# A change to a kernel

A Trainium2 kernel in Tile for eight cores. Each change is traced through the code before it is run; then its result is given, and at the end why.

## The inputs

From the reference program:

~~~python
kernel_name = 'mk_flamingo_gated_d2_seqx_r8_54fc59'
~~~

The reference program's inputs, by name, type and shape, before any split over the cores:

~~~text
x: bfloat16 [8, 128, 256]
fside_S2_0: bfloat16 [128]
ctx_2048: bfloat16 [8, 128, 256]
mask_Bx1x2048_fk1: bfloat16 [8, 1, 256]
g_xattn: bfloat16 [2]
g_ffn: bfloat16 [2]
L0_xattn_k: bfloat16 [16, 256]
L0_ffn_kernel: bfloat16 [256, 256]
L0_ffn_bias: bfloat16 [256]
L1_xattn_Wq: bfloat16 [128, 128]
L1_xattn_bq: bfloat16 [128]
L1_xattn_Wk: bfloat16 [128, 128]
L1_xattn_bk: bfloat16 [128]
L1_xattn_Wv: bfloat16 [128, 128]
L1_xattn_bv: bfloat16 [128]
L1_ffn_gate_w: bfloat16 [8, 256]
L1_ffn_w_gate: bfloat16 [8, 256, 176]
L1_ffn_w_up: bfloat16 [8, 256, 176]
L1_ffn_w_down: bfloat16 [8, 176, 256]
L1_ffn_sw_gate: bfloat16 [256, 704]
L1_ffn_sw_up: bfloat16 [256, 704]
L1_ffn_sw_down: bfloat16 [704, 256]
L1_ffn_shared_gate_w: bfloat16 [256, 1]
~~~

## The kernel

This version passes the check below.

~~~python
import numpy as np
import ml_dtypes
import concourse.bass as bass
from concourse import mybir
BF = mybir.dt.bfloat16
F16 = mybir.dt.float16
F32 = mybir.dt.float32
I8 = mybir.dt.int8
ALU = mybir.AluOpType
ACT = mybir.ActivationFunctionType
AX = mybir.AxisListType
P = 128
D = 256
NH0, HD0 = 16, 8
NH1 = 16
NE, FI, FS = 8, 176, 704
OFF = 1536.0
EPS = 1e-5
def input_shard_spec():
    b = ("core_a", "core_b", "hbm")
    return {
        "x": (b, None, None),
        "ctx_2048": (b, None, None),
        "mask_Bx1x2048_fk1": (b, None, None),
    }
def _const_table():
    c = {}
    p = np.arange(P)
    c["exp"] = (p[:, None] % 32 == np.arange(256)[None, :] // 8).astype(float)
    c["tri"] = (p[:, None] + p[None, :] >= 127).astype(float)
    c["ex2"] = (p[:, None] % 16 == np.arange(P)[None, :] // 8).astype(float)
    c["m16"] = (p[:, None] // 16 == np.arange(8)[None, :]).astype(float)
    z = np.zeros((P, 240))
    for hh in range(2):
        for i in range(8):
            for j in range(8):
                z[hh * 64 + i * 8 + j, 112 + hh * 8 + j] = 1.0
    c["sel"] = z
    c["blk"] = (p[:, None] // 8 == p[None, :] // 8).astype(float)
    c["hm"] = ((p[:, None] // 8) % 4 == np.arange(4)[None, :]).astype(float)
    c["ones"] = np.ones((P, P))
    c["zero"] = np.zeros((P, P))
    off, o, cols = {}, 0, []
    for k, v in c.items():
        off[k] = (o, v.shape[1])
        o += v.shape[1]
        cols.append(v)
    return np.concatenate(cols, 1).astype(ml_dtypes.bfloat16), off
def kernel(tc, ins, outs):
    nc = tc.nc
    table, off = _const_table()
    cdram = nc.inline_tensor(table)
    with tc.sbuf_pool(name="work", bufs=1) as wp:
        def st(shape, dt, name, **kw):
            return wp.tile(shape, dt, name=name, **kw)
        every = st([P, 8, D], BF, "every")
        mine = st([P, D], BF, "mine")
        with tc.manual_schedule():
            _body(tc, nc, ins, st, off, cdram, mine)
        ov = outs[0][:, :, :].rearrange("r p f -> p r f")
        parts = [slice(n, n + 32) for n in range(0, P, 32)]
        with tc.collective(replica_groups=[list(range(8))], shared_outs=[every[:]], sems=len(parts)) as cc:
            for n, hf in enumerate(parts):
                cc.remote_dma_broadcast_einops(every[hf], mine[hf], remote_sem=cc.sems[n], repeat="R p f -> S p R f")
            for n, hf in enumerate(parts):
                cc.wait_inc(cc.sems[n], 16, acquire=[every[hf]])
        for hf in parts:
            nc.sync.dma_start(out=ov[hf], in_=every[hf])
def _body(tc, nc, ins, st, off, cdram, mine):
    V_, S_, G_, T_, SY = nc.vector, nc.scalar, nc.gpsimd, nc.tensor, nc.sync
    x_sb = st([P, D], BF, "x_sb")
    c_sb = st([P, D], BF, "c_sb")
    NC1 = off["sel"][0]
    cst = st([P, NC1], BF, "cst")
    cs2 = st([P, off["zero"][0] - NC1], BF, "cs2")
    T_sb = st([P, NH0, D], BF, "T_sb")
    skip = st([P, 1], BF, "skip")
    gts = st([P, 4], BF, "gts")
    kd = ins["L0_xattn_k"][:, :]
    kscr = nc.dram_tensor("kscr", [8, 384], BF)
    kern = st([P, 2, D], BF, "kern")
    b0 = st([P, D], BF, "b0")
    b0c = st([P, 2], BF, "b0c")
    wqkv = st([P, 3, P], BF, "wqkv")
    bqk = st([P, 2], BF, "bqk")
    bv = st([1, P], BF, "bv")
    ms16 = st([P, 2], BF, "ms16")
    mrow = st([1, D], BF, "mrow")
    gw = st([9, D], BF, "gw")
    wg = st([P, NE, 2, FI], BF, "wg")
    wu = st([P, NE, 2, FI], BF, "wu")
    sg = st([P, 2, FS], BF, "sg")
    su = st([P, 2, FS], BF, "su")
    wd = st([P, 11, D], BF, "wd")
    sd = st([P, 6, D], BF, "sd")
    gx, gf, bb, mk = ins["g_xattn"][:], ins["g_ffn"][:], ins["L0_ffn_bias"][:], ins["mask_Bx1x2048_fk1"][0, 0, :]
    def C(k):
        o, n = off[k]
        return cst[:, o : o + n] if o < NC1 else cs2[:, o - NC1 : o - NC1 + n]
    def load_T(h, src, base, step):
        SY.dma_start(out=T_sb[:, h : h + 4, :], in_=bass.AP(tensor=src.tensor, offset=base, ap=[[1, P], [step, 4], [1, D]]))
    SY.dma_start(out=x_sb[:], in_=ins["x"][0, :, :])
    S_.dma_start(out=c_sb[:], in_=ins["ctx_2048"][0, :, :])
    ks = kscr[:, :]
    SY.dma_start(out=b0[:], in_=bass.AP(tensor=bb.tensor, offset=0, ap=[[0, P], [1, D]]))
    load_T(4, kd, 4 * D - 127, D)
    SY.dma_start(out=cst[:], in_=cdram[:, 0:NC1])
    load_T(8, kd, 8 * D - 127, D)
    SY.dma_start(
        out=bass.AP(tensor=ks.tensor, offset=P, ap=[[4 * 384, 2], [384, 4], [1, D]]),
        in_=bass.AP(tensor=kd.tensor, offset=0, ap=[[12 * D, 2], [D, 4], [1, D]]))
    SY.dma_start(out=kscr[:, 0:P], in_=cdram[0:8, off["zero"][0] : off["zero"][0] + P])
    SY.dma_start(out=kern[:], in_=ins["L0_ffn_kernel"][:, :].rearrange("(c p) f -> p c f", p=P))
    SY.dma_start(out=cs2[:], in_=cdram[:, NC1 : off["zero"][0]])
    SY.dma_start(out=b0c[:], in_=bass.AP(tensor=bb.tensor, offset=0, ap=[[1, P], [P, 2]]))
    load_T(12, ks, 4 * 384 + 1, 384)
    load_T(0, ks, 1, 384)
    for n, k in enumerate(["L1_xattn_Wq", "L1_xattn_Wk", "L1_xattn_Wv"]):
        SY.dma_start(out=wqkv[:, n, :], in_=ins[k][:, :])
    SY.dma_start(out=bqk[:, 0:1], in_=ins["L1_xattn_bq"][:].rearrange("(p o) -> p o", o=1))
    SY.dma_start(out=bqk[:, 1:2], in_=ins["L1_xattn_bk"][:].rearrange("(p o) -> p o", o=1))
    SY.dma_start(out=ms16[:], in_=bass.AP(tensor=mk.tensor, offset=mk.offset, ap=[[1, P], [P, 2]]))
    SY.dma_start(out=bv[:], in_=ins["L1_xattn_bv"][:].rearrange("(o p) -> o p", o=1))
    SY.dma_start(out=gw[0:8, :], in_=ins["L1_ffn_gate_w"][:, :])
    SY.dma_start(out=gw[8:9, :], in_=ins["L1_ffn_shared_gate_w"][:, :].rearrange("d o -> o d"))
    SY.dma_start(out=mrow[:], in_=ins["mask_Bx1x2048_fk1"][0, :, :])
    for w, k in ((wg, "L1_ffn_w_gate"), (wu, "L1_ffn_w_up")):
        SY.dma_start(out=w[:].rearrange("p e c i -> p e (c i)"), in_=ins[k][:, :, :].rearrange("e (p c) i -> p e (c i)", c=2))
    SY.dma_start(out=sg[:], in_=ins["L1_ffn_sw_gate"][:, :].rearrange("(p c) i -> p c i", c=2))
    SY.dma_start(out=su[:], in_=ins["L1_ffn_sw_up"][:, :].rearrange("(p c) i -> p c i", c=2))
    SY.dma_start(out=sd[:, 0:5, :], in_=ins["L1_ffn_sw_down"][0 : 5 * P, :].rearrange("(c p) h -> p c h", p=P))
    SY.dma_start(out=sd[64:P, 5, :], in_=ins["L1_ffn_sw_down"][5 * P : FS, :])
    SY.dma_start(
        out=wd[:], in_=ins["L1_ffn_w_down"][:, :, :].rearrange("e i h -> (e i) h").rearrange("(c p) h -> p c h", p=P)
    )
    nhalf = st([P, 1], F32, "nhalf")
    V_.memset(nhalf[:], -0.5)
    warm = st([P, 1], F32, "warm")
    S_.preload_act_table_set("natural_log_exp_and_others")
    eps = st([P, 1], F32, "eps")
    V_.memset(eps[:], EPS)
    ident = st([P, P], BF, "ident")
    identf = st([P, P], F32, "identf")
    zz = st([P, 2 * D], BF, "zz")
    V_.memset(zz[:], 0.0)
    G_.memset(ident[:], 1.0)
    G_.affine_select(
        out=ident[:], in_=ident[:], pattern=[[-1, P]], compare_op=ALU.is_equal, fill=0.0, base=0, channel_multiplier=1)
    G_.dma_start(out=skip[:], in_=ins["fside_S2_0"][:].rearrange("(p o) -> p o", o=1))
    G_.dma_start(out=gts[:, 0:2], in_=bass.AP(tensor=gx.tensor, offset=0, ap=[[0, P], [1, 2]]))
    G_.dma_start(out=gts[:, 2:4], in_=bass.AP(tensor=gf.tensor, offset=0, ap=[[0, P], [1, 2]]))
    V_.tensor_copy(out=identf[:], in_=ident[:])
    ident = ident[:]
    dcol = st([1, 8, 10], BF, "dcol")
    V_.memset(dcol[:], 0.0)
    V_.memset(dcol[:, :, 8:9], 1.0)
    magic = st([P, 1], F32, "magic")
    V_.memset(magic[:], 1.0)
    row = st([1, 3, P], F16, "row")
    V_.memset(row[:, 0, :], 1.0)
    V_.memset(row[:, 1:3, :], -OFF)
    def chunks(ap):
        return ap.rearrange("p (c m) -> p c m", c=2)
    def pow_rstd(var, rs, scale, nm):
        ve = st([P, 1], F32, "ve" + nm)
        G_.tensor_scalar(out=ve[:], in0=var, scalar1=scale, scalar2=EPS, op0=ALU.mult, op1=ALU.add)
        G_.tensor_tensor(out=rs[:], in0=ve[:], in1=nhalf[:], op=ALU.pow)
    def act_rstd(ss, rs):
        S_.activation(out=rs[:], in_=ss[:], func=ACT.Ln, scale=1.0 / D, bias=eps[:])
        S_.activation(out=rs[:], in_=rs[:], func=ACT.Exp, scale=-0.5)
    with (
        tc.psum_pool(name="ps_t", bufs=1) as ps_t,
        tc.psum_pool(name="ps_y", bufs=2) as ps_y,
        tc.psum_pool(name="ps_w", bufs=2) as ps_w,
    ):
        spare = ps_t.tile([P, 2 * D], F32, name="spare", tag="d")
        def busy(n):
            for _ in range(n):
                T_.matmul(spare[:], zz[:, 0:P], zz[:], start=True, stop=True)
        busy(6)
        s6 = st([P, 6], F32, "s6")
        mv = st([P, 2], F32, "mv")
        V_.bn_stats(out=s6[:], in_=x_sb[:])
        V_.bn_aggr(out=mv[:], in_=s6[:])
        v = st([P, 2, P], F32, "v")
        V_.tensor_scalar(out=v[:], in0=chunks(x_sb[:])[:, :, ::-1], scalar1=mv[:, 0:1], scalar2=None, op0=ALU.subtract)
        am = st([P, 4], F32, "am")
        ami = st([P, 4], F32, "ami")
        V_.tensor_reduce(out=am[:, 2:3], in_=b0[:], axis=AX.X, op=ALU.max, apply_absolute_value=True)
        V_.tensor_scalar(out=am[:, 2:3], in0=am[:, 2:3], scalar1=1.0 / 127.0, scalar2=1e-35, op0=ALU.mult, op1=ALU.max)
        V_.reciprocal(out=ami[:, 2:3], in_=am[:, 2:3])
        r0 = st([P, 1], F32, "r0")
        sr = st([P, 1], F32, "sr")
        pow_rstd(mv[:, 1:2], r0, 1.0, "0")
        vc = st([P, 2, P], F32, "vc")
        vx = st([P, 2, P], F16, "vx")
        G_.tensor_tensor(out=vc[:], in0=v[:][:, :, ::-1], in1=chunks(c_sb[:]), op=ALU.mult)
        G_.tensor_tensor(out=sr[:], in0=skip[:], in1=r0[:], op=ALU.mult)
        G_.tensor_scalar(out=vx[:], in0=vc[:], scalar1=0.0, scalar2=sr[:], op0=ALU.add, op1=ALU.mult)
        gt = st([P, 4], F32, "gt")
        cT_ps = ps_t.tile([P, 2, P], BF, name="cT_ps", tag="a")
        cT = st([P, 2, P], BF, "cT")
        cr = st([P, 2, P], BF, "cr")
        S_.copy(out=cr[:], in_=chunks(c_sb[:])[:, :, ::-1])
        for c in range(2):
            T_.transpose(cT_ps[:, c, :], cr[:, c, :], ident)
        S_.copy(out=cT[:], in_=cT_ps[:])
        vT_ps = ps_t.tile([P, 2, P], F32, name="vT_ps", tag="b")
        for c in range(2):
            T_.transpose(vT_ps[:, c, :], v[:, c, :], identf[:])
        vT2 = spare[:, 0:D].rearrange("p (c a d) -> p c a d", c=2, a=4)
        for c in range(2):
            T_.transpose(spare[:, c * P : (c + 1) * P], v[:, c, :], identf[:])
        vTs = st([P, 2, 64], F32, "vTs")
        vTv = vTs[:].rearrange("p c (a d) -> p c a d", a=2)
        ex2 = st([P, P], F32, "ex2")
        rm = st([P, 8], F32, "rm")
        rx = st([P, 8], F32, "rx")
        S_.copy(out=ex2[:], in_=C("ex2"))
        S_.copy(out=vTv, in_=vT2[:, :, 0::3, :])
        x1r = st([P, 8, D], F32, "x1r")
        xps = {}
        def expand(t2):
            xps[t2] = xp = ps_w.tile([P, 2, D], F32, name="xp", tag="w")
            for n in range(2):
                eo = off["exp"][0] + n * P
                T_.matmul(xp[:, n, :], cst[16 * t2 : 16 * t2 + 32, eo : eo + P], c_sb[16 * t2 : 16 * t2 + 32, :], start=True, stop=True)
        def evac(t2):
            for n in range(2):
                S_.activation(out=x1r[:, t2 + n, :], in_=xps[t2][:, n, :], func=ACT.Copy, scale=rx[:, t2 + n : t2 + n + 1])
        expand(2)
        kv = st([P, 2, NH0, 8, 8], F16, "kv")
        def mkkv(eng, vT, h0, o, cc=(0, 1)):
            for c in cc:
                eng.tensor_tensor(
                    out=kv[:, c, h0 : h0 + 4, :, :],
                    in0=vT[:, c, o : o + 32].rearrange("p (h i) -> p h i", i=8).unsqueeze(3).to_broadcast([P, 4, 8, 8]),
                    in1=cT[:, c, h0 * 8 : h0 * 8 + 32].rearrange("p (h j) -> p h j", j=8).unsqueeze(2).to_broadcast([P, 4, 8, 8]),
                    op=ALU.mult)
        mkkv(V_, vT_ps, 4, 32, (0,))
        V_.tensor_scalar(out=rm[:], in0=C("m16"), scalar1=r0[:], scalar2=None, op0=ALU.mult)
        mkkv(V_, vT_ps, 4, 32, (1,))
        rx_ps = ps_t.tile([P, 8], F32, name="rx_ps", tag="a")
        T_.matmul(rx_ps[:], ex2[:], rm[:], start=True, stop=True)
        S_.copy(out=rx[:], in_=rx_ps[:])
        evac(2)
        S_.activation(out=gt[:], in_=gts[:], func=ACT.Exp, scale=2.0)
        Tt = st([P, 8, P], BF, "Tt")
        tri = C("tri").unsqueeze(1).to_broadcast([P, 4, P])
        V_.tensor_tensor(out=Tt[:, 0:4, :], in0=T_sb[:, 4:8, 0:P], in1=tri, op=ALU.mult)
        G_.tensor_tensor(out=Tt[:, 4:8, :], in0=T_sb[:, 8:12, 0:P], in1=tri, op=ALU.mult)
        mkkv(V_, vT_ps, 8, 64)
        mkkv(G_, vTs, 12, 32)
        mkkv(G_, vTs, 0, 0)
        yx = st([P, 8, D], F16, "yx")
        def conv(t, y_ps, n):
            for hh in range(2):
                h = 2 * t + hh
                o = y_ps[hh * 64 : hh * 64 + 64, n, :]
                l0 = kv[:, 0, h, :, :].rearrange("p i j -> p (i j)")
                l1 = kv[:, 1, h, :, :].rearrange("p i j -> p (i j)")
                if 4 <= h < 12:
                    tr = Tt[:, h - 4, :]
                    T_.matmul(o[:, 0:P], l0, tr, start=True, stop=False, skip_group_check=True)
                    T_.matmul(o[:, P:D], l0, T_sb[:, h, P:D], start=False, stop=False, skip_group_check=True)
                else:
                    tr = T_sb[:, h, 0:P]
                    T_.matmul(o, l0, T_sb[:, h, :], start=True, stop=False, skip_group_check=True)
                T_.matmul(o[:, P:D], l1, tr, start=False, stop=True, skip_group_check=True)
        def gate(t, y_ps, n):
            V_.tensor_tensor(out=yx[:, t, :], in0=y_ps[:, n, :], in1=x1r[:, t, :], op=ALU.mult)
        acc = ps_t.tile([P, D], F32, name="acc", tag="c")
        def gather(t, first=False, last=False):
            so = off["sel"][0] - NC1
            T_.matmul(acc[:], cs2[:, so + 112 - 16 * t : so + 240 - 16 * t], yx[:, t, :], start=first, stop=last)
        def y_tile():
            return ps_y.tile([P, 2, D], F32, name="y_ps")
        expand(4)
        evac(4)
        S_.activation(out=gt[:], in_=gt[:], func=ACT.Ln, bias=magic[:])
        ya = y_tile()
        conv(2, ya, 0)
        conv(3, ya, 1)
        S_ps = ps_t.tile([P, D], F32, name="S_ps", tag="b")
        T_.matmul(S_ps[:], C("blk"), vx[:].rearrange("p c m -> p (c m)"), start=True, stop=True)
        kT = ps_t.tile([P, 2, D], BF, name="kT", tag="a")
        for f in range(2):
            for c in range(2):
                T_.transpose(kT[:, f, c * P : (c + 1) * P], kern[:, c, f * P : (f + 1) * P], ident)
        yb = y_tile()
        conv(4, yb, 0)
        conv(5, yb, 1)
        expand(6)
        lnb = st([P, 1], F32, "lnb")
        S_.activation(out=lnb[:], in_=am[:, 2:3], func=ACT.Ln)
        evac(6)
        S_.activation(out=gt[:], in_=gt[:], func=ACT.Exp, scale=-1.0)
        z = st([P, D], F16, "z")
        gate(2, ya, 0)
        gate(3, ya, 1)
        V_.tensor_tensor(out=z[:], in0=S_ps[:], in1=c_sb[:], op=ALU.mult)
        gate(4, yb, 0)
        gate(5, yb, 1)
        expand(0)
        evac(0)
        S_.activation(out=gt[:], in_=gt[:], func=ACT.Identity, scale=-2.0, bias=magic[:])
        gather(2, first=True)
        T_.matmul(acc[:], ident, z[:], start=False, stop=False)
        ya = y_tile()
        conv(6, ya, 0)
        conv(7, ya, 1)
        gather(3)
        V_.tensor_reduce(out=am[:, 0:2], in_=kT[:], axis=AX.X, op=ALU.max, apply_absolute_value=True)
        V_.tensor_scalar(out=am[:, 0:2], in0=am[:, 0:2], scalar1=1.0 / 127.0, scalar2=1e-35, op0=ALU.mult, op1=ALU.max)
        V_.reciprocal(out=ami[:, 0:2], in_=am[:, 0:2])
        gate(6, ya, 0)
        gate(7, ya, 1)
        yb = y_tile()
        conv(0, yb, 0)
        conv(1, yb, 1)
        gather(4)
        gather(5)
        gather(6)
        gather(7)
        gate(0, yb, 0)
        gate(1, yb, 1)
        gather(0)
        gather(1, last=True)
        x1 = st([P, D], F32, "x1")
        sm1 = st([P, 1], F32, "sm1")
        nm1 = st([P, 1], F32, "nm1")
        xc = st([P, D + 1], F32, "xc")
        G_.memset(xc[:, D : D + 1], 1e-35)
        qt = st([P, 2, D], I8, "qt")
        for f in range(2):
            S_.activation(out=qt[:, f, :], in_=kT[:, f, :], func=ACT.Copy, scale=ami[:, f : f + 1])
        V_.scalar_tensor_tensor(out=x1[:], in0=acc[:], scalar=gt[:, 0:1], in1=x_sb[:], op0=ALU.mult, op1=ALU.add, accum_out=sm1[:])
        V_.tensor_scalar(out=nm1[:], in0=sm1[:], scalar1=-1.0 / D, scalar2=None, op0=ALU.mult)
        qb = st([P, 2], I8, "qb")
        qbi = st([P, 2], BF, "qbi")
        G_.tensor_scalar(out=qb[:], in0=b0c[:], scalar1=ami[:, 2:3], scalar2=-127.0, op0=ALU.mult, op1=ALU.max)
        G_.tensor_copy(out=qbi[:], in_=qb[:])
        kq = st([P, 2, D], F16, "kq")
        for f in range(2):
            G_.tensor_scalar(out=kq[:, f, :], in0=qt[:, f, :], scalar1=am[:, f : f + 1], scalar2=0.0, op0=ALU.mult, op1=ALU.add)
        wT_ps = ps_w.tile([P, 3, P], BF, name="wT_ps", tag="w")
        for n in range(3):
            T_.transpose(wT_ps[:, n, :], wqkv[:, n, :], ident)
        busy(2)
        wT = st([P, 3, P], BF, "wT")
        S_.copy(out=wT[:], in_=wT_ps[:])
        k_ps = ps_w.tile([P, D], F32, name="k_ps", tag="w")
        T_.matmul(k_ps[:], wT[:, 1, :], c_sb[:], start=True, stop=True)
        busy(2)
        rs1 = st([P, 1], F32, "rs1")
        vs1 = st([P, 1], F32, "vs1")
        sq = st([P, D], F32, "sq")
        S_.activation(out=sq[:], in_=x1[:], func=ACT.Square, bias=nm1[:], accum_out=vs1[:])
        sd1 = st([P, 1], F32, "sd1")
        S_.activation(out=sd1[:], in_=vs1[:], func=ACT.Ln, scale=1.0 / D, bias=eps[:])
        sb1 = st([P, 1], F32, "sb1")
        S_.activation(out=sb1[:], in_=sd1[:], func=ACT.Exp, scale=0.5, bias=lnb[:])
        S_.activation(out=rs1[:], in_=sd1[:], func=ACT.Exp, scale=-0.5)
        xcc = st([P, D], F32, "xcc")
        V_.tensor_scalar(out=xc[:, 0:D], in0=x1[:], scalar1=nm1[:], scalar2=1.0 / 127.0, op0=ALU.add, op1=ALU.mult)
        G_.tensor_scalar(out=xcc[:], in0=x1[:], scalar1=nm1[:], scalar2=1.0, op0=ALU.add, op1=ALU.mult)
        a0 = st([P, 4], F32, "a0")
        V_.tensor_reduce(out=a0[:, 0:1], in_=xc[:], axis=AX.X, op=ALU.max, apply_absolute_value=True)
        V_.reciprocal(out=a0[:, 1:2], in_=a0[:, 0:1])
        hl = st([P, 2], BF, "hl")
        iv = st([P, 1], F32, "iv")
        G_.tensor_tensor(out=iv[:], in0=sb1[:], in1=a0[:, 1:2], op=ALU.mult)
        G_.tensor_copy(out=hl[:, 0:1], in_=iv[:])
        G_.tensor_tensor(out=hl[:, 1:2], in0=iv[:], in1=hl[:, 0:1], op=ALU.subtract)
        G_.tensor_scalar(out=a0[:, 2:3], in0=a0[:, 0:1], scalar1=rs1[:], scalar2=gt[:, 2:3], op0=ALU.mult, op1=ALU.mult)
        b0_ps = ps_w.tile([2, D], F32, name="b0_ps", tag="w")
        for c in range(2):
            T_.matmul(b0_ps[:, c * P : (c + 1) * P], qbi[:, c : c + 1].to_broadcast([P, 2]), ident, start=True, stop=True)
        b0r = st([2, D], BF, "b0r")
        S_.copy(out=b0r[:], in_=b0_ps[:])
        kqp = ps_t.tile([P, 2, D], F32, name="kqp", tag="a")
        for f in range(2):
            for c in range(2):
                T_.matmul(kqp[:, c, f * P : (f + 1) * P], kq[:, f, c * P : (c + 1) * P], ident, start=True, stop=True)
        kqd = st([P, 2, D], F16, "kqd")
        S_.copy(out=kqd[:], in_=kqp[:])
        q0 = st([P, D], F16, "q0")
        V_.tensor_scalar(out=q0[:], in0=xcc[:], scalar1=a0[:, 1:2], scalar2=OFF, op0=ALU.mult, op1=ALU.add)
        qT_ps = ps_t.tile([P, 2, P], F32, name="qT_ps", tag="b")
        qT = st([P, 2, P], BF, "qT")
        T_.matmul(qT_ps[:], row[:, 0, :], row[:, 1:3, :], start=True, stop=False, skip_group_check=True)
        busy(2)
        for c in range(2):
            T_.matmul(qT_ps[:, c, :], q0[:, c * P : (c + 1) * P], ident, start=False, stop=True, skip_group_check=True)
        ivr = st([2, P], BF, "ivr")
        T_.matmul(spare[0:2, 0:P], hl[:], ident, start=True, stop=True)
        S_.copy(out=ivr[:], in_=spare[0:2, 0:P])
        V_.tensor_scalar(out=qT[:], in0=qT_ps[:], scalar1=127.0, scalar2=-127.0, op0=ALU.min, op1=ALU.max)
        y2 = ps_t.tile([P, D], F32, name="y2", tag="c")
        for c in range(2):
            T_.matmul(y2[:], qT[:, c, :], kqd[:, c, :], start=(c == 0), stop=False)
        T_.matmul(y2[:], ivr[:], b0r[:], start=False, stop=True)
        yb16 = st([P, D], BF, "yb16")
        yq = st([P, D], I8, "yq")
        e0 = st([P, 3], F32, "e0")
        V_.tensor_scalar(out=yb16[:], in0=y2[:], scalar1=1.0 / 127.0, scalar2=1e-35, op0=ALU.mult, op1=ALU.max, accum_out=e0[:, 0:1])
        V_.reciprocal(out=e0[:, 1:2], in_=e0[:, 0:1])
        bqkf = st([P, 2], F32, "bqkf")
        hmf = st([P, 2, 4], F32, "hmf")
        ms = st([P, 2], F32, "ms")
        tmr = st([1, D], BF, "tmr")
        negm = st([1, D], BF, "negm")
        V = st([P, 2, NH1, 10], F16, "V")
        G_.tensor_copy(out=ms[:], in_=ms16[:])
        G_.tensor_copy(out=bqkf[:], in_=bqk[:])
        G_.tensor_copy(out=hmf[:, 0, :], in_=C("hm"))
        G_.tensor_scalar(out=hmf[:, 1, :], in0=hmf[:, 0, :], scalar1=bqkf[:, 1:2], scalar2=None, op0=ALU.mult)
        G_.tensor_tensor(out=e0[:, 2:3], in0=e0[:, 0:1], in1=a0[:, 2:3], op=ALU.mult)
        V_.tensor_scalar(out=yq[:], in0=y2[:], scalar1=e0[:, 1:2], scalar2=0.0, op0=ALU.mult, op1=ALU.max)
        x2 = st([P, D], F32, "x2")
        s62 = st([P, 6], F32, "s62")
        mv2 = st([P, 2], F32, "mv2")
        nm2 = mv2[:, 0:1]
        V_.scalar_tensor_tensor(out=x2[:], in0=yq[:], scalar=e0[:, 2:3], in1=x1[:], op0=ALU.mult, op1=ALU.add)
        V_.bn_stats(out=s62[:], in_=x2[:])
        V_.bn_aggr(out=mv2[:], in_=s62[:])
        ones = C("ones")
        v_ps = ps_w.tile([P, 2, P], F32, name="v_ps", tag="w")
        for c in range(2):
            T_.matmul(v_ps[:, c, :], c_sb[:, c * P : (c + 1) * P], wT[:, 2, :], start=True, stop=False)
            T_.matmul(v_ps[:, c, :], ones[0:1, :], bv[:], start=False, stop=True)
        km = st([P, 4, D], F16, "km")
        for j in range(4):
            S_.activation(out=km[:, j, :], in_=k_ps[:], func=ACT.Identity, scale=hmf[:, 0, j : j + 1], bias=hmf[:, 1, j : j + 1])
        for c in range(2):
            S_.activation(
                out=V[:, c, :, 0:8], in_=v_ps[:, c, :].rearrange("p (h d) -> p h d", d=8), func=ACT.Copy, scale=ms[:, c : c + 1])
            G_.tensor_copy(out=V[:, c, :, 8:9], in_=ms[:, c : c + 1].unsqueeze(2).to_broadcast([P, NH1, 1]))
        busy(8)
        gT_ps = ps_w.tile([P, 2, 10], BF, name="gT_ps", tag="w")
        for c in range(2):
            T_.transpose(gT_ps[:, c, 0:9], gw[:, c::2], ident[0:9, 0:9])
        busy(3)
        n2 = st([P, D], F16, "n2")
        rs2 = st([P, 1], F32, "rs2")
        wqr = st([P, P], F16, "wqr")
        gwT = st([P, 2, 9], BF, "gwT")
        S_.activation(out=rs2[:], in_=mv2[:, 1:2], func=ACT.Ln, bias=eps[:])
        S_.activation(out=rs2[:], in_=rs2[:], func=ACT.Exp, scale=-0.5)
        V_.tensor_scalar(out=n2[:], in0=x2[:], scalar1=nm2, scalar2=None, op0=ALU.subtract)
        S_.copy(out=gwT[:], in_=gT_ps[:, :, 0:9])
        G_.tensor_scalar(out=tmr[:], in0=mrow[:], scalar1=-1e38, scalar2=1e38, op0=ALU.mult, op1=ALU.add)
        G_.tensor_scalar(out=tmr[:], in0=tmr[:], scalar1=1.0, scalar2=1e-30, op0=ALU.mult, op1=ALU.add)
        G_.tensor_scalar(out=negm[:], in0=mrow[:], scalar1=-1.0, scalar2=1e6 * np.sqrt(8.0), op0=ALU.add, op1=ALU.mult)
        V_.tensor_scalar(out=wqr[:], in0=wT[:, 0, :], scalar1=rs2[:], scalar2=None, op0=ALU.mult)
        q_ps = [ps_t.tile([P, P], F32, name="q_ps" + g, tag=g) for g in "bc"]
        q = st([P, D], F16, "q")
        for t in range(2):
            T_.matmul(q_ps[t][:], wqr[:], n2[:, t * P : (t + 1) * P], start=True, stop=True)
        V_.tensor_scalar(out=q[:, 0:P], in0=q_ps[0][:], scalar1=bqkf[:, 0:1], scalar2=None, op0=ALU.add)
        S_.activation(out=q[:, P:D], in_=q_ps[1][:], func=ACT.Identity, bias=bqkf[:, 0:1])
        busy(2)
    isq = 1.0 / np.sqrt(8.0)
    with (
        tc.psum_pool(name="ps_s", bufs=3, reuse_waits="tile") as ps_s,
        tc.psum_pool(name="ps_o", bufs=1, reuse_waits="tile") as ps_o,
        tc.sbuf_pool(name="pp", bufs=3) as pp,
    ):
        o_ps = [ps_o.tile([P, 2 * D], F32, name=f"o_ps{g}") for g in range(2)]
        ov = [o[:, 0:160].rearrange("p (t h e) -> p t h e", t=2, h=8) for o in o_ps]
        on = st([P, 2, NH1, 8], F16, "on")
        den = st([P, 2, NH1], F32, "den")
        NG = 8
        sps, pes = {}, {}
        def init(banks=(0, 1)):
            for g in banks:
                T_.matmul(o_ps[g][:], zz[:, 0:P], zz[:], start=True, stop=False, skip_group_check=True)
                for t in range(2):
                    T_.matmul(
                        ov[g][:, t, :, :], tmr[:, t * P : (t + 1) * P], dcol[:], start=False, stop=False, skip_group_check=True)
        def scores(k):
            j, gg = k // 2, k % 2
            s_ps = sps[k] = ps_s.tile([P, 2, 2, D], F32, name="s_ps")
            for c in range(2):
                for g2 in range(2):
                    r = 32 * (2 * gg + g2)
                    T_.matmul(s_ps[:, g2, c, :], km[r : r + 32, j, c * P : (c + 1) * P], q[r : r + 32, :], start=True, stop=True)
        def expo(k):
            pe = pes[k] = pp.tile([P, 2, 2, D], BF, name="pe")
            S_.activation(out=pe[:], in_=sps[k][:], func=ACT.Exp, scale=isq)
        def pv(k):
            j, gg = k // 2, k % 2
            for g2 in range(2):
                h = 4 * (2 * gg + g2) + j
                for t in range(2):
                    for c in range(2):
                        T_.matmul(
                            ov[gg][:, t, 4 * g2 + j, 0:9], pes[k][:, g2, c, t * P : (t + 1) * P], V[:, c, h, 0:9],
                            start=False, stop=(c == 1), skip_group_check=True)
        def norm(g, sl):
            n = len(range(*sl.indices(8)))
            hd = slice(8 * g + sl.start, 8 * g + sl.stop, sl.step)
            V_.reciprocal(out=den[:, :, hd], in_=ov[g][:, :, sl, 8:9].rearrange("p t h o -> p t (h o)"))
            V_.tensor_tensor(
                out=on[:, :, hd, :], in0=ov[g][:, :, sl, 0:8], in1=den[:, :, hd].unsqueeze(3).to_broadcast([P, 2, n, 8]), op=ALU.mult)
        def hs(k):
            return k % 2, slice(k // 2, k // 2 + 5, 4)
        qa = st([P, 2], F32, "qa")
        qk = st([P, 1], BF, "qk")
        bd = st([1, 1], F32, "bd")
        flag = st([1, 1], mybir.dt.int32, "flag")
        V_.tensor_reduce(out=qa[:, 0:1], in_=q[:], axis=AX.X, op=ALU.max, apply_absolute_value=True)
        V_.tensor_reduce(out=qa[:, 1:2], in_=km[:].rearrange("p j s -> p (j s)"), axis=AX.X, op=ALU.max, apply_absolute_value=True)
        V_.tensor_tensor(out=qk[:], in0=qa[:, 0:1], in1=qa[:, 1:2], op=ALU.mult)
        cen = st([P, 3 * P], F16, "cen")
        V_.memset(cen[:], -1.0 / D)
        V_.tensor_tensor(out=cen[:, P : 2 * P], in0=cen[:, P : 2 * P], in1=ident, op=ALU.add)
        x2c = st([P, D], F32, "x2c")
        V_.tensor_scalar(out=x2c[:], in0=x2[:], scalar1=nm2, scalar2=None, op0=ALU.subtract)
        for k in range(3):
            scores(k)
        init()
        T_.matmul(o_ps[1][0:1, D : D + P], qk[:], C("blk"), start=False, stop=True, skip_group_check=True)
        V_.tensor_reduce(out=bd[:], in_=o_ps[1][0:1, D : D + P], axis=AX.X, op=ALU.max)
        V_.tensor_scalar(out=flag[:], in0=bd[:], scalar1=60.0 / isq, scalar2=None, op0=ALU.is_le)
        E = mybir.EngineType
        for k in range(NG - 1):
            expo(k)
            if k == 4:
                ok = nc.values_load(flag[0:1, 0:1], engines=[E.PE, E.DVE, E.Activation, E.Pool, E.SP], min_val=0, max_val=1)
            pv(k)
            if k + 3 < NG:
                scores(k + 3)
            norm(*hs(k))
        expo(NG - 1)
        with tc.If(ok < 1, preferred_fallthrough_block=False):
            init()
            qm = st([P, 4, D], F16, "qm")
            V_.memset(qm[:], 0.0)
            for a in range(4):
                V_.tensor_copy(out=qm[32 * a : 32 * a + 32, a, :], in_=q[32 * a : 32 * a + 32, :])
            with tc.For_i(0, 4) as j:
                for a in range(4):
                    s_ps = ps_s.tile([P, 2, 2, D], F32, name="s_ps")
                    mx = st([P, 2], F32, "mx", bufs=2)
                    pr = st([P, 2, D], BF, "pr", bufs=2)
                    pT = pes[NG - 1][:, a - 2, :, :] if a >= 2 else st([P, 2, D], BF, "pT", bufs=2)[:]
                    for t in range(2):
                        T_.matmul(s_ps[:, 0, t, :], qm[:, a, t * P : (t + 1) * P], km[:, bass.ds(j, 1), :], start=True, stop=False)
                        T_.matmul(s_ps[:, 0, t, :], ones[0:1, :], negm[:], start=False, stop=True)
                    V_.tensor_reduce(out=mx[:], in_=s_ps[:, 0, :, :], axis=AX.X, op=ALU.max)
                    V_.tensor_scalar(out=mx[:], in0=mx[:], scalar1=-isq, scalar2=None, op0=ALU.mult)
                    for t in range(2):
                        S_.activation(out=pr[:, t, :], in_=s_ps[:, 0, t, :], func=ACT.Exp, scale=isq, bias=mx[:, t : t + 1])
                    for t in range(2):
                        for c in range(2):
                            T_.matmul(s_ps[:, 1, t, c * P : (c + 1) * P], pr[:, t, c * P : (c + 1) * P], ident, start=True, stop=True)
                    for c in range(2):
                        V_.tensor_copy(
                            out=pT[:, c, :].rearrange("p (t m) -> p t m", t=2), in_=s_ps[:, 1, :, c * P : (c + 1) * P])
                    for t in range(2):
                        for c in range(2):
                            T_.matmul(
                                ov[a // 2][:, t, bass.ds(j + 4 * (a % 2), 1), 0:9], pT[:, c, t * P : (t + 1) * P], V[:, c, bass.ds(j + 4 * a, 1), 0:9],
                                start=False, stop=(c == 1), skip_group_check=True)
            for g in range(2):
                norm(g, slice(0, 8, 1))
            init((1,))
        pv(NG - 1)
        norm(*hs(NG - 1))
        for _ in range(2):
            T_.matmul(o_ps[0][:, D : 2 * D], zz[:, 0:P], zz[:, 0:D], start=False, stop=True, skip_group_check=True)
        S_.activation(out=warm[:], in_=nhalf[:], func=ACT.Silu)
        xq = ps_s.tile([P, 2, 2, D], F32, name="s_ps")
        xo = ps_s.tile([P, 2, 2, D], F32, name="s_ps")
        ont = [on[:, t, :, :].rearrange("p h d -> p (h d)") for t in range(2)]
        for t in range(2):
            T_.matmul(xq[:, 0, 0, :], ont[t], cen[:, (1 - t) * P : (3 - t) * P], start=(t == 0), stop=(t == 1))
        for t in range(2):
            T_.matmul(xo[:, 0, 0, t * P : (t + 1) * P], ont[t], ident, start=True, stop=True)
        n3 = st([P, D], F16, "n3")
        x3 = st([P, D], F32, "x3")
        V_.scalar_tensor_tensor(out=n3[:], in0=xq[:, 0, 0, :], scalar=gt[:, 1:2], in1=x2c[:], op0=ALU.mult, op1=ALU.add)
        V_.scalar_tensor_tensor(out=x3[:], in0=xo[:, 0, 0, :], scalar=gt[:, 1:2], in1=x2[:], op0=ALU.mult, op1=ALU.add)
    with (
        tc.psum_pool(name="ps_f", bufs=1, reuse_waits="tile") as ps_f,
        tc.psum_pool(name="ps_g", bufs=2, reuse_waits="tile") as ps_g,
        tc.psum_pool(name="ps_u", bufs=3, reuse_waits="tile") as ps_u,
    ):
        vs3 = st([P, 1], F32, "vs3")
        rs = st([P, 3], F32, "rs3")
        S_.activation(out=sq[:], in_=n3[:], func=ACT.Square, accum_out=vs3[:])
        ve3 = st([P, 1], F32, "ve3")
        G_.tensor_scalar(out=ve3[:], in0=vs3[:], scalar1=1.0 / D, scalar2=EPS, op0=ALU.mult, op1=ALU.add)
        G_.tensor_tensor(out=rs[:, 0:1], in0=ve3[:], in1=nhalf[:], op=ALU.pow)
        fb = ps_f.tile([P, 2 * D], F32, name="fb")
        f_ps, r_ps = fb[:, 0:D], fb[:, 0:9]
        spare = ps_f.tile([P, 2 * D], F32, name="spare", tag="t", bufs=2)
        def busy(n):
            for _ in range(n):
                T_.matmul(spare[:], zz[:, 0:P], zz[:], start=True, stop=True)
        busy(2)
        nT_ps = fb[:, D : 2 * D].rearrange("p (c m) -> p c m", c=2)
        for c in range(2):
            T_.matmul(nT_ps[:, c, :], n3[:, c::2], ident, start=True, stop=True)
        nT = st([P, 2, P], F16, "nT")
        V_.tensor_copy(out=nT[:], in_=nT_ps)
        busy(1)
        for c in range(2):
            T_.matmul(r_ps, nT[:, c, :], gwT[:, c, :], start=(c == 0), stop=(c == 1))
        m8 = st([P, 8], F32, "m8")
        nb = st([P, 1], F32, "nb")
        th = st([P, 9], F32, "th")
        cw = st([P, 9], F32, "cw")
        comb = st([P, 9], F32, "comb")
        V_.tensor_scalar(out=rs[:, 1:2], in0=rs[:, 0:1], scalar1=-0.5, scalar2=None, op0=ALU.mult)
        V_.max(out=m8[:], in_=r_ps[:, 0:8])
        V_.tensor_scalar(out=nb[:], in0=m8[:, 0:1], scalar1=m8[:, 1:2], scalar2=rs[:, 1:2], op0=ALU.add, op1=ALU.mult)
        n3n = st([P, D], F16, "n3n")
        nTn = st([P, 2, P], F16, "nTn")
        V_.tensor_scalar(out=n3n[:], in0=n3[:], scalar1=rs[:, 0:1], scalar2=None, op0=ALU.mult)
        h = st([P, 4, 352], BF, "h")
        hT = st([P, 17, P], BF, "hT")
        gps = {}
        cs0 = [0, P, 2 * P, 3 * P, 4 * P, FS - P]
        def gu(n, what="gu"):
            todo = []
            if "g" in what:
                gps[n, 0] = ps_g.tile([P, 384], F32, name="g_ps")
                todo.append((gps[n, 0], wg, sg))
            if "u" in what:
                gps[n, 2] = ps_u.tile([P, 384], F32, name="u_ps")
                todo.append((gps[n, 2], wu, su))
            for ps, wr, ws in todo:
                if n < 4:
                    for c in range(2):
                        T_.matmul(
                            ps[:, 0:352].rearrange("p (e i) -> p e i", e=2), nT[:, c, :], wr[:, 2 * n : 2 * n + 2, c, :], start=(c == 0), stop=(c == 1))
                else:
                    for i in range(3):
                        o = cs0[3 * (n - 4) + i]
                        for c in range(2):
                            T_.matmul(ps[:, i * P : (i + 1) * P], ws[:, c, o : o + P], nTn[:, c, :], start=(c == 0), stop=(c == 1))
        def silu(n):
            sl = gps[n, 1] = st([P, 384], BF, "sl", bufs=3)
            if n < 4:
                S_.activation(out=sl[:, 0:352], in_=gps[n, 0][:, 0:352], func=ACT.Silu, scale=rs[:, 0:1])
            else:
                S_.activation(out=sl[:], in_=gps[n, 0][:], func=ACT.Silu)
        def hmul(n):
            if n < 4:
                for e in range(2):
                    a, b = 176 * e, 176 * e + 176
                    V_.scalar_tensor_tensor(
                        out=h[:, n, a:b], in0=gps[n, 2][:, a:b], scalar=comb[:, 2 * n + e : 2 * n + e + 1], in1=gps[n, 1][:, a:b],
                        op0=ALU.mult, op1=ALU.mult)
            else:
                o = 11 + 3 * (n - 4)
                V_.tensor_tensor(
                    out=hT[:, o : o + 3, :].rearrange("p k m -> p (k m)"), in0=gps[n, 2][:], in1=gps[n, 1][:], op=ALU.mult)
        ends = [0, 2, 5, 8, 11]
        hf = h[:].rearrange("p n i -> p (n i)")
        tps = {}
        def flip(n):
            t_ps = tps[n] = ps_f.tile([P, 3, P], BF, name="t_ps", tag="t", bufs=2)
            for i in range(ends[n], ends[n + 1]):
                T_.transpose(t_ps[:, i - ends[n], :], hf[:, i * P : (i + 1) * P], ident)
        def fcopy(n, eng):
            lo, hi = ends[n], ends[n + 1]
            eng(out=hT[:, lo:hi, :], in_=tps[n][:, 0 : hi - lo, :])
        def down(n):
            for i in range(ends[n], ends[n + 1]):
                T_.matmul(f_ps, hT[:, i, :], wd[:, i, :], start=(i == 0), stop=(i == 10))
        def sdown(out, n):
            for i in range(3 * n, 3 * n + 3):
                r = slice(64, P) if i == 5 else slice(0, P)
                T_.matmul(out, hT[r, 11 + i, :], sd[r, i, :], start=(i == 0), stop=(i == 5))
        SC, VC = S_.copy, V_.tensor_copy
        gu(0)
        gu(1)
        for c in range(2):
            T_.matmul(spare[:, c * P : (c + 1) * P], n3n[:, c::2], ident, start=True, stop=True)
        S_.activation(out=th[:, 0:8], in_=r_ps[:, 0:8], func=ACT.Tanh, scale=rs[:, 0:1], bias=nb[:])
        silu(0)
        silu(1)
        S_.copy(out=nTn[:], in_=spare[:, 0:D].rearrange("p (c m) -> p c m", c=2))
        V_.tensor_scalar(out=cw[:, 0:8], in0=th[:, 0:8], scalar1=1.0, scalar2=rs[:, 1:2], op0=ALU.add, op1=ALU.mult)
        V_.scalar_tensor_tensor(out=comb[:, 0:8], in0=r_ps[:, 0:8], scalar=m8[:, 1:2], in1=cw[:, 0:8], op0=ALU.is_ge, op1=ALU.mult)
        hmul(0)
        gu(2)
        gu(3, "g")
        flip(0)
        silu(2)
        S_.activation(out=th[:, 8:9], in_=r_ps[:, 8:9], func=ACT.Tanh, scale=rs[:, 1:2])
        fcopy(0, SC)
        hmul(1)
        gu(3, "u")
        flip(1)
        down(0)
        silu(3)
        fcopy(1, SC)
        hmul(2)
        gu(4)
        flip(2)
        down(1)
        silu(4)
        fcopy(2, SC)
        hmul(3)
        gu(5)
        flip(3)
        down(2)
        hmul(4)
        silu(5)
        fcopy(3, SC)
        V_.tensor_scalar(out=cw[:, 8:9], in0=th[:, 8:9], scalar1=-0.5, scalar2=0.5, op0=ALU.mult, op1=ALU.add)
        ng = st([P, 1], F32, "ng")
        V_.tensor_scalar(out=ng[:], in0=gt[:, 3:4], scalar1=-1.0, scalar2=None, op0=ALU.mult)
        V_.tensor_tensor(out=comb[:, 8:9], in0=cw[:, 8:9], in1=gt[:, 3:4], op=ALU.mult)
        s_ps = ps_f.tile([P, D], F32, name="sh_ps", tag="t", bufs=2)
        sdown(s_ps[:], 0)
        down(3)
        hmul(5)
        V_.scalar_tensor_tensor(out=x3[:], in0=f_ps, scalar=ng[:], in1=x3[:], op0=ALU.mult, op1=ALU.add)
        sdown(s_ps[:], 1)
        V_.scalar_tensor_tensor(out=mine[:], in0=s_ps[:], scalar=comb[:, 8:9], in1=x3[:], op0=ALU.mult, op1=ALU.add)
~~~

## The check

Each version is built for the chip and then run in the instruction-level simulator with its race detector on. The run must end, and the outputs must be finite and agree with the reference within bounds. A version can fail by a data race, a semaphore race, a deadlock, NaN or inf, wrong values, a read of memory that it has not written, or a refusal by the build. The simulator fills memory that was never written with NaN and refuses most reads of bytes that still belong to an earlier tile. Tile gives a tile its slot at its first write; tiles of one tag take their slots in the order in which the code first writes them, while other ready work may be reordered; a deadlock over slots is found when the kernel is built.

## Change 1, to the kernel above

~~~diff
--- before.py
+++ after.py
@@ -343,14 +343,18 @@
         kq = st([P, 2, D], F16, "kq")
         for f in range(2):
             G_.tensor_scalar(out=kq[:, f, :], in0=qt[:, f, :], scalar1=am[:, f : f + 1], scalar2=0.0, op0=ALU.mult, op1=ALU.add)
-        wT_ps = ps_w.tile([P, 3, P], BF, name="wT_ps", tag="w")
+        wg_ps = ps_w.tile([P, 3 * P + 20], BF, name="wT_ps", tag="w")
+        wT_ps = wg_ps[:, 0 : 3 * P].rearrange("p (n m) -> p n m", n=3)
+        gT_ps = wg_ps[:, 3 * P : 3 * P + 20].rearrange("p (c e) -> p c e", c=2)
         for n in range(3):
             T_.transpose(wT_ps[:, n, :], wqkv[:, n, :], ident)
         busy(2)
         wT = st([P, 3, P], BF, "wT")
-        S_.copy(out=wT[:], in_=wT_ps[:])
+        S_.copy(out=wT[:], in_=wT_ps)
         k_ps = ps_w.tile([P, D], F32, name="k_ps", tag="w")
         T_.matmul(k_ps[:], wT[:, 1, :], c_sb[:], start=True, stop=True)
+        for c in range(2):
+            T_.transpose(gT_ps[:, c, 0:9], gw[:, c::2], ident[0:9, 0:9])
         busy(2)
         rs1 = st([P, 1], F32, "rs1")
         vs1 = st([P, 1], F32, "vs1")
@@ -382,6 +386,8 @@
         for f in range(2):
             for c in range(2):
                 T_.matmul(kqp[:, c, f * P : (f + 1) * P], kq[:, f, c * P : (c + 1) * P], ident, start=True, stop=True)
+        gwT = st([P, 2, 9], BF, "gwT")
+        S_.copy(out=gwT[:], in_=gT_ps[:, :, 0:9])
         kqd = st([P, 2, D], F16, "kqd")
         S_.copy(out=kqd[:], in_=kqp[:])
         q0 = st([P, D], F16, "q0")
@@ -389,7 +395,6 @@
         qT_ps = ps_t.tile([P, 2, P], F32, name="qT_ps", tag="b")
         qT = st([P, 2, P], BF, "qT")
         T_.matmul(qT_ps[:], row[:, 0, :], row[:, 1:3, :], start=True, stop=False, skip_group_check=True)
-        busy(2)
         for c in range(2):
             T_.matmul(qT_ps[:, c, :], q0[:, c * P : (c + 1) * P], ident, start=False, stop=True, skip_group_check=True)
         ivr = st([2, P], BF, "ivr")
@@ -437,18 +442,14 @@
                 out=V[:, c, :, 0:8], in_=v_ps[:, c, :].rearrange("p (h d) -> p h d", d=8), func=ACT.Copy, scale=ms[:, c : c + 1])
             G_.tensor_copy(out=V[:, c, :, 8:9], in_=ms[:, c : c + 1].unsqueeze(2).to_broadcast([P, NH1, 1]))
         busy(8)
-        gT_ps = ps_w.tile([P, 2, 10], BF, name="gT_ps", tag="w")
-        for c in range(2):
-            T_.transpose(gT_ps[:, c, 0:9], gw[:, c::2], ident[0:9, 0:9])
-        busy(3)
+        for _ in range(2):
+            T_.matmul(spare[:, 0:D], zz[:, 0:P], zz[:, 0:D], start=True, stop=True)
         n2 = st([P, D], F16, "n2")
         rs2 = st([P, 1], F32, "rs2")
         wqr = st([P, P], F16, "wqr")
-        gwT = st([P, 2, 9], BF, "gwT")
         S_.activation(out=rs2[:], in_=mv2[:, 1:2], func=ACT.Ln, bias=eps[:])
         S_.activation(out=rs2[:], in_=rs2[:], func=ACT.Exp, scale=-0.5)
         V_.tensor_scalar(out=n2[:], in0=x2[:], scalar1=nm2, scalar2=None, op0=ALU.subtract)
-        S_.copy(out=gwT[:], in_=gT_ps[:, :, 0:9])
         G_.tensor_scalar(out=tmr[:], in0=mrow[:], scalar1=-1e38, scalar2=1e38, op0=ALU.mult, op1=ALU.add)
         G_.tensor_scalar(out=tmr[:], in0=tmr[:], scalar1=1.0, scalar2=1e-30, op0=ALU.mult, op1=ALU.add)
         G_.tensor_scalar(out=negm[:], in0=mrow[:], scalar1=-1.0, scalar2=1e6 * np.sqrt(8.0), op0=ALU.add, op1=ALU.mult)
@@ -459,7 +460,6 @@
             T_.matmul(q_ps[t][:], wqr[:], n2[:, t * P : (t + 1) * P], start=True, stop=True)
         V_.tensor_scalar(out=q[:, 0:P], in0=q_ps[0][:], scalar1=bqkf[:, 0:1], scalar2=None, op0=ALU.add)
         S_.activation(out=q[:, P:D], in_=q_ps[1][:], func=ACT.Identity, bias=bqkf[:, 0:1])
-        busy(2)
     isq = 1.0 / np.sqrt(8.0)
     with (
         tc.psum_pool(name="ps_s", bufs=3, reuse_waits="tile") as ps_s,
~~~

### Trace

1. The hunks, in order.
 - The tile named `wT_ps`, pool `ps_w`, tag "w", grows from 384 to 404 BF columns and becomes `wg_ps`. It has two views, `wT_ps` (columns 0-383) and `gT_ps` (384-403).
 - The `wT` copy reads the view. The two `gw` transposes move to just after the `k_ps` matmul.
 - `gwT` and its ScalarE copy move to between the `kqp` matmuls and the `kqd` copy.
 - `busy(2)` before the `q0` matmuls goes.
 - The separate `gT_ps` tile, its transposes and `busy(3)` become two 256-column matmuls into `spare`. The old `gwT` copy goes.
 - The last `busy(2)` goes.

2. Does the wider tile fit? 404 x 2 = 808 bytes per partition, inside one 2 KiB bank. The tag is already sized by `xp`, [P,2,256] F32 = 2048 bytes. There is no growth. The views rearrange 384 = 3 x 128 and 20 = 2 x 10 correctly.

3. Are the moved transposes legal? `gw[:, c::2]` is 9 partitions by 128 columns, BF; the output is [128,9] BF. The starts are columns 384 and 394, bytes 768 and 788, both 4-byte aligned. The Trainium skill's PSUM page says a 2-byte transpose writes pairs, so an odd count zeroes the following half-word. Columns 393 and 403 are that padding, and `gT_ps[:, :, 0:9]` never reads them. The transposes also clear bits in the bank, but nothing accumulates there. `gw` rows 0-7 and 8 come from two earlier DMAs. Contents are sound.

4. Is the late write into `wg_ps` a conflict with the `wT` copy? The `k_ps` matmul reads `wT`, which that copy writes, and precedes the transposes on TensorE. The copy has therefore finished. No collision.

5. Who holds the two "w" slots? The pool is `tc.psum_pool(name="ps_w", bufs=2)`. First writes in order: xp(2) slot 0, xp(4) slot 1, xp(6) slot 0, xp(0) slot 1, `wg_ps` slot 0, `k_ps` slot 1, `b0_ps`, `v_ps`. Each `xp` is read by its `evac` before its slot comes round again: evac(6) precedes `wg_ps`, evac(0) precedes `k_ps`.

6. What frees a slot for `b0_ps`? Before the change, `wT_ps` ended at `S_.copy(out=wT[:], in_=wT_ps[:])`, well before `b0_ps`. Now the same tile is also read by `S_.copy(out=gwT[:], in_=gT_ps[:, :, 0:9])`, and a release depends on all accessors. The other holder, `k_ps`, is last read by the four `km` activations, later still. With either choice of slot, `b0_ps` waits for a ScalarE instruction written after its own matmuls.

7. Can that ScalarE instruction run first? ScalarE order is: ... `rs1`, `S_.copy(out=b0r[:], in_=b0_ps[:])`, `S_.copy(out=gwT[:], ...)`, `S_.copy(out=kqd[:], in_=kqp[:])`, ... `km`. The `b0r` copy needs the `b0_ps` matmuls. Those need `wg_ps` released, hence the `gwT` copy. The Trainium skill states that ScalarE's queue is strict FIFO, so the `gwT` copy cannot pass the waiting `b0r` copy. The circle is `b0_ps` matmul -> `gwT` copy -> `b0r` copy -> `b0_ps` matmul.

8. Could the scheduler lift the `gwT` copy over `b0r`? Its data is ready after the transposes, so a reordering would open the circle. The code is traced under `with tc.manual_schedule():`, whose implementation is not printed. The name points to written order, and the surrounding code fits that. `ya` is rewritten after gates 2 and 3, `kqp` after both `qt` activations, flip(2) after fcopy(0), scores(k+3) after expo(k). Each reuse is written behind the last reader of the tile it displaces. The new `b0_ps` breaks that pattern. This is the one uncertainty.

9. The remaining places. `v_ps` follows the `b0r` copy and would reuse a slot normally. The new `spare[:, 0:D]` matmuls come after the `ivr` copy has read `spare` and have start=True; no one reads them. The removed `busy` calls carried no data: `qT_ps` starts with the `row` matmul, start=True, and the `q0` matmuls add to it in another bank. `gwT` is written before its only readers, the `r_ps` matmuls, and its name remains in `_body`. These close.

10. Weighing: values, bounds and engine rules hold. The fault met first is the slot circle of steps 6 and 7: two slots, three tiles live at once, with the release queued behind the consumer of the third. In written order it is certain and independent of timing. The forecast is a deadlock, probably found at the build, with lifting of the `gwT` copy as an escape.

Verdict before the run: it deadlocks (chance of passing: 8 in 100).

### Result

The version deadlocked.

~~~text
concourse.bass_interp.DeadlockException: Deadlock detected!
Tile b0_ps_404 (needed by I-405, InstMatmult from kernel.py::382) is waiting for a slot of tag 'w' of pool 'ps_w' (bufs=2); all of that tag's slots are held by k_ps_377, wT_ps_369.
If the tiles on a line above must be live at the same time, raise bufs= for their tag or give some of them another tag.
Core 0, ins I-406, InstMatmult from kernel.py::382 deadlocked waiting for instruction I-405, InstMatmult from kernel.py::382 to start in instruction I-406
Core 0, ins I-408, InstTensorCopy from kernel.py::384 deadlocked waiting for instruction I-405, InstMatmult from kernel.py::382 to complete in instruction I-408
Core 0, ins I-408, InstTensorCopy from kernel.py::384 deadlocked waiting for instruction I-406, InstMatmult from kernel.py::382 to complete in instruction I-408
Core 0, ins I-410, InstMatmult from kernel.py::388 deadlocked waiting for instruction I-406, InstMatmult from kernel.py::382 to start in instruction I-410
Core 0, ins I-411, InstMatmult from kernel.py::388 deadlocked waiting for instruction I-410, InstMatmult from kernel.py::388 to start in instruction I-411
Core 0, ins I-412, InstMatmult from kernel.py::388 deadlocked waiting for instruction I-410, InstMatmult from kernel.py::388 to start in instruction I-412
Core 0, ins I-413, InstMatmult from kernel.py::388 deadlocked waiting for instruction I-410, InstMatmult from concourse/kernel
~~~

## Trying a fix

Steps 6 and 7 found this fault: `b0_ps_404` needs tag 'w', held by `wT_ps_369` and `k_ps_377`, while the `b0r` copy, I-408, waits for I-405 and I-406. A repair must put the `gwT` copy ahead of the `b0r` copy on ScalarE.

~~~diff
--- before.py
+++ after.py
@@ -378,4 +378,6 @@
         G_.tensor_tensor(out=hl[:, 1:2], in0=iv[:], in1=hl[:, 0:1], op=ALU.subtract)
         G_.tensor_scalar(out=a0[:, 2:3], in0=a0[:, 0:1], scalar1=rs1[:], scalar2=gt[:, 2:3], op0=ALU.mult, op1=ALU.mult)
+        gwT = st([P, 2, 9], BF, "gwT")
+        S_.copy(out=gwT[:], in_=gT_ps[:, :, 0:9])
         b0_ps = ps_w.tile([2, D], F32, name="b0_ps", tag="w")
         for c in range(2):
@@ -387,6 +389,4 @@
             for c in range(2):
                 T_.matmul(kqp[:, c, f * P : (f + 1) * P], kq[:, f, c * P : (c + 1) * P], ident, start=True, stop=True)
-        gwT = st([P, 2, 9], BF, "gwT")
-        S_.copy(out=gwT[:], in_=gT_ps[:, :, 0:9])
         kqd = st([P, 2, D], F16, "kqd")
         S_.copy(out=kqd[:], in_=kqp[:])
~~~

The `gwT` copy now depends only on transposes issued before `b0_ps`, so it ends and frees the slot of `wT_ps`. `k_ps` keeps the other slot until `km`, and `v_ps` follows `b0_ps` after the `b0r` copy. No tile or byte is added. The remaining risk is a fault after the deadlock point, in the shortened filler matmuls or the later pools; none was found in the code. Chance of passing: 92 in 100.

The patched version passed the check.

The pass confirms that freeing the slot of `wT_ps` before `b0_ps` cures the deadlock; the patched version was not run on a chip. The packed tile stays. The `b0_ps` matmuls now wait behind `sq` to `rs1` on ScalarE, an overlap given up. "A repair must put the `gwT` copy ahead" is too strong: a separate `gT_ps` tile, first written after the `b0r` copy, would also free the slot.

## Why change 1 failed

The rule, from the notes on Tile and the check's text: a tag with two slots cannot give a third tile its first write until one holder's last accessor has run. An in-order queue must not place that accessor behind a reader of the third tile. Before the change, `wT_ps` ended at the `wT` copy, and the separate `gT_ps` tile came after the `b0r` copy and the `km` activations.

The trace in hindsight. The forecast was right, and steps 5 to 7 decided it; they hold.

Step 8 rested on an unprinted part, how `tc.manual_schedule()` orders work. The result settles that doubt for this version: the `gwT` copy was not lifted over the `b0r` copy. Step 9's closings on values had no run behind them while the version deadlocked. The pass of the patched version, which keeps the moved transposes, the new `spare` matmuls and the removed `busy` calls, agrees with them.

To carry over. When a change packs a second result into an existing PSUM tile, find the tile's new last reader and check that, in its engine's written order, it does not stand behind an instruction that needs a later tile of the same tag for which no other slot comes free.
